# A change to a kernel

A Trainium2 kernel in raw Bass. Each change is traced through the code before it is run; then its result is given, and at the end why.

## The inputs

The reference program's inputs, by name, type and shape:

~~~text
L0_attn_x: float32 [1, 8192, 512]
L0_attn_W_qkv: float32 [512, 1536]
L0_attn_b_qkv: float32 [1536]
L0_attn_W_out: float32 [512, 512]
L0_attn_b_out: float32 [512]
L0_ffn_w_gate: int32 [1536, 512]
L0_ffn_w_up: int32 [1536, 512]
L0_ffn_w_down: int32 [512, 1536]
L0_c: float32 [1, 512]
L0_wmod: float32 [512, 3072]
~~~

## The kernel

This version passes the check below. Parts that the changes do not touch are left out, as marked.

~~~python
from contextlib import ExitStack
import numpy as np
import concourse.bass as bass
from concourse import mybir
F32 = mybir.dt.float32
F32R = mybir.dt.float32r
I32 = mybir.dt.int32
ALU = mybir.AluOpType
ACT = mybir.ActivationFunctionType
AX = mybir.AxisListType
P = 128
L = 8192
D = 512
HID = 1536
E = 32
C = D // P
HB = HID // P
HPC = P // E
GT = 4
GN = GT * P
NG = L // GN
UNITS = 3 * C
EPS_LN = 1e-5
EPS_FEAT = 1e-4
EPS_DEN = 1e-6
Q_SCALE = float(E) ** -0.5
EXACT = 4096.0
SA, CA, SB, CB = range(4)
SA_MOD, CA_MOD, GA_MOD, SB_MOD, CB_MOD, GB_MOD = range(6)
W_SCALE = float(np.float32(1.0 / 127.0))
def wait(eng, sem, value):
    if not isinstance(value, int) or value > 0:
        eng.wait_ge(sem, value)
def groups(eng, first, last, body):
    for g in range(first):
        body(g, g % 2)
    with eng.Fori(first // 2, last // 2) as pair:
        for parity in range(2):
# ... lines 39 to 45 stand in the diff
            return top.enter_context(nc.semaphore(name))
        def sbuf(stack, name, shape, dt=F32):
            return stack.enter_context(nc.sbuf_tensor(name, shape, dt))
        def psum(stack, name, shape):
            return stack.enter_context(nc.psum_tensor(name, shape, F32))
        x_mid = nc.dram_tensor("x_mid", (L, D), F32, kind="Internal").ap()
        gb_dram = nc.dram_tensor("gb_dram", (1, D), F32, kind="Internal").ap()
        ident = sbuf(top, "ident", [P, P])
        mod_col = sbuf(top, "mod_col", [P, 4, C])
        half_neg = sbuf(top, "half_neg", [P, GT])
        wide = sbuf(top, "wide", [1, 1], I32)
        w_hi = sbuf(top, "w_hi", [P, C, 4 * D], F32R)
        w_lo = sbuf(top, "w_lo", [P, C, 4 * D], F32R)
        xt_hi = [sbuf(top, f"xt_hi{i}", [P, C, GN], F32R) for i in range(2)]
        xt_lo = [sbuf(top, f"xt_lo{i}", [P, C, GN], F32R) for i in range(2)]
        with ExitStack() as attn:
            ga_row = sbuf(attn, "ga_row", [P, D])
            gabo_row = sbuf(attn, "gabo_row", [P, D])
            bv_row = sbuf(attn, "bv_row", [P, D])
            qk_bias = sbuf(attn, "qk_bias", [P, 2, C])
            causal = sbuf(attn, "causal", [P, P])
            head_diag = sbuf(attn, "head_diag", [P, P])
            head_ones = sbuf(attn, "head_ones", [P, P], F32R)
            c_col = sbuf(attn, "c_col", [P, C])
            xg = sbuf(attn, "xg", [P, GT, D])
            stats = sbuf(attn, "stats", [P, GT, 6])
            mean_var = sbuf(attn, "mean_var", [P, GT, 2])
            var_eps = sbuf(attn, "var_eps", [P, GT])
# ... lines 74 to 191 stand in the diff
        z_exp = sbuf(s, "z_exp", [P, 2, GN])
        z_relu = sbuf(s, "z_relu", [P, 2, GN])
        xf = sbuf(s, "xf", [P, 2, GN])
        qt = [sbuf(s, f"qt{i}", [P, C, GN]) for i in range(2)]
        kt = [sbuf(s, f"kt{i}", [P, C, GN]) for i in range(2)]
        v = [sbuf(s, f"v{i}", [P, GT, D]) for i in range(2)]
        k_sum = sbuf(s, "k_sum", [P, 2, GN])
        k_past = sbuf(s, "k_past", [P, C])
        prod = sbuf(s, "prod", [P, GN])
        prod_hi = sbuf(s, "prod_hi", [P, GN], F32R)
        prod_lo = sbuf(s, "prod_lo", [P, GN], F32R)
        r_den = [sbuf(s, f"r_den{i}", [P, C, GN]) for i in range(2)]
        probs = sbuf(s, "probs", [P, HPC, C * P])
        kv_diag = sbuf(s, "kv_diag", [P, C, P])
        k_tok = sbuf(s, "k_tok", [P, D])
        a_t = sbuf(s, "a_t", [P, D])
        a_hi = sbuf(s, "a_hi", [P, D], F32R)
        a_lo = sbuf(s, "a_lo", [P, D], F32R)
        x_res = sbuf(s, "x_res", [P, 2, D])
        y = sbuf(s, "y", [P, D])
        ones = sbuf(s, "ones_col", [P, 1])
        most = sbuf(s, "most", [P, 3 * C])
        beyond = sbuf(s, "beyond", [P, 1])
        pj = psum(s, "pj", [P, 2, 512])
        sc = psum(s, "sc", [P, HPC, 512])
        num = psum(s, "num", [P, 512])
        state = psum(s, "state", [P, 512])
# ... lines 219 to 226 stand in the diff
            sem("ffn_w_ready"), sem("most_ready"), sem("beyond_ready"), sem("beyond_ps"), sem("wide_ready"))
        pj_ready, exp_ready, relu_ready, emin_ready, phi_ready = (sem("pj_ready"), sem("exp_ready"), sem("relu_ready"),
                                                                  sem("emin_ready"), sem("phi_ready"))
        v_ready, ksum_ready, prod_ready, prod_hi_ready, prod_lo_ready = (
            sem("v_ready"), sem("ksum_ready"), sem("prod_ready"), sem("prod_hi_ready"), sem("prod_lo_ready"))
        past_ready, gb_ready, gb_saved = sem("past_ready"), sem("gb_ready"), sem("gb_saved")
        den_ps, den_ready, rden_ready = sem("den_ps"), sem("den_ready"), sem("rden_ready")
        sc_ready, probs_ready, late_read = sem("sc_ready"), sem("probs_ready"), sem("late_read")
        num_ready, a_ready, a_hi_ready, a_lo_ready = sem("num_ready"), sem("a_ready"), sem("a_hi_ready"), sem("a_lo_ready")
        kt_ps, ktok_ready, state_ready, kv_ready = sem("kt_ps"), sem("ktok_ready"), sem("state_ready"), sem("kv_ready")
        op_ready, y_gated, xr_ready, y_ready = sem("op_ready"), sem("y_gated"), sem("xr_ready"), sem("y_ready")
        x_groups = x.rearrange("a (g t p) d -> (a g) p t d", t=GT, p=P)
        x_tiles = x.rearrange("a (t p) d -> (a t) p d", p=P)
        mid_tiles = x_mid.rearrange("(t p) d -> t p d", p=P)
        mid_groups = x_mid.rearrange("(g t p) d -> g p t d", t=GT, p=P)
        raw = [buf[:, :, :].rearrange("p c n -> p (c n)")[:, 0:HID].bitcast(I32)
# ... lines 243 to 252 stand in the diff
            return (u % 2, u // 2) if u < 2 * C else (2, u - 2 * C)
        block = s.enter_context(nc.Block())
        @block.sync
        def _(sp):
            def load_group(g):
                wait(sp, xt_ps, C * g)
                sp.dma_start(xg[:, :, :], x_groups[g, :, :, :] if isinstance(g, int) else
                             x_groups[bass.ds(g, 1), :, :, :].rearrange("a p t d -> (a p) t d")).then_inc(x_in, 16)
            def load_residual(tile, slot, uses):
                wait(sp, y_out[slot], 16 * uses)
                sp.dma_start(x_res[:, slot, :], x_tiles[tile, :, :] if isinstance(tile, int) else
                             x_tiles[bass.ds(tile, 1), :, :].rearrange("a p d -> (a p) d")).then_inc(xr_in[slot], 16)
            def store(tile, slot):
                wait(sp, y_ready, tile + 1)
                sp.dma_start(mid_tiles[tile, :, :] if isinstance(tile, int) else
                             mid_tiles[bass.ds(tile, 1), :, :].rearrange("a p d -> (a p) d"),
                             x_res[:, slot, :]).then_inc(y_out[slot], 16)
            def load_piece(i):
                if i == 0:
                    sp.wait_ge(xt_ps, (NG + 1) * C)
                elif i == 1:
                    sp.wait_ge(state_ready, (NG - 1) * GT)
                    sp.wait_ge(a_ready, (NG - 1) * GT)
                wait(sp, most_ready, i - RAW + 1)
                if i - RAW < 2 * C:
                    wait(sp, ffn_w_ready, i - RAW + 1)
# ... lines 279 to 290 stand in the diff
                if not isinstance(g, int) or g + 2 < NG:
                    load_group(g + 2)
                elif g + 2 == NG:
                    sp.wait_ge(y_out[0], 16 * GT // 2)
                    sp.wait_ge(y_out[1], 16 * GT // 2)
                    sp.wait_ge(xt_ps, C * NG)
                    sp.dma_start(xg[:, :, :], mid_groups[0, :, :, :]).then_inc(x_in, 16)
# ... lines 298 to 314 left out
        def _(pool):
            def rstd_of(g):
                wait(pool, var_ready, g + 1)
                pool.tensor_tensor(out=rstd[:, :], in0=var_eps[:, :], in1=half_neg[:, :], op=ALU.pow).then_inc(rstd_ready, 1)
# ... lines 319 to 334 left out
            def a_low(tile):
                wait(pool, a_hi_ready, tile + 1)
                pool.tensor_tensor(out=a_lo[:, :], in0=a_t[:, :], in1=a_hi[:, :].bitcast(F32),
                                   op=ALU.subtract).then_inc(a_lo_ready, 1)
            def add_bias(tile, slot, uses):
                wait(pool, xr_in[slot], 16 * (uses + 1))
                pool.tensor_tensor(out=x_res[:, slot, :], in0=x_res[:, slot, :], in1=gabo_row[:, :],
                                   op=ALU.add).then_inc(xr_ready, 1)
            def residual(tile, slot):
                wait(pool, xr_ready, tile + 1)
                wait(pool, y_gated, tile + 1)
                pool.tensor_tensor(out=x_res[:, slot, :], in0=y[:, :], in1=x_res[:, slot, :],
                                   op=ALU.add).then_inc(y_ready, 1)
            def last_bias(g, t):
                tile = g * GT + t - 1
                if not isinstance(tile, int) or tile >= 0:
                    add_bias(tile, (t + 1) % 2, g * 2 + (t - 1) // 2)
            def last_residual(g, t):
# ... lines 353 to 372 stand in the diff
            def group(g, parity):
                ahead = not isinstance(g, int) or g + 1 < NG
                two_ahead = not isinstance(g, int) or g + 2 <= NG
                n = g + 1
                other = 1 - parity
# ... lines 378 to 422 left out
        def _(act):
            def xt_full(g, c, bank):
                shift, scale = (SB, CB) if isinstance(g, int) and g == NG else (SA, CA)
                wait(act, xt_ps, g * C + c + 1)
                wait(act, xt_lo_done, g * C + c - 1)
                act.activation(xf[:, c % 2, :], bank, ACT.Identity, bias=mod_col[:, shift, c:c + 1],
                               scale=mod_col[:, scale, c:c + 1]).then_inc(xf_ready, 1)
# ... lines 430 to 432 left out
            def exp_relu(g, n):
                kind, c = unit_of(n)
                bias, scale = qk_bias[:, 1 - kind, c:c + 1], (1.0, Q_SCALE)[kind]
# ... lines 436 to 443 left out
            def den_out(g, parity, c, bank):
                wait(act, den_ps, g * C + c + 1)
                act.activation(r_den[parity][:, c, :], bank, ACT.Copy, bias=EPS_DEN).then_inc(den_ready, 1)
            def k_rows(tile):
                wait(act, kt_ps, tile + 1)
                wait(act, state_ready, tile)
                act.activation(k_tok[:, :], turn_bank, ACT.Copy).then_inc(ktok_ready, 1)
            def state_out(tile):
                wait(act, state_ready, tile + 1)
                act.activation(kv_diag[:, :, :].rearrange("p c f -> p (c f)"), state[:, :], ACT.Copy).then_inc(kv_ready, 1)
            def a_high(tile):
                wait(act, a_ready, tile + 1)
                wait(act, op_ready, tile)
                act.activation(a_hi[:, :], a_t[:, :], ACT.Copy).then_inc(a_hi_ready, 1)
            def ffn_weights(t):
                for i in ((0, 1), (2, 3, 4), (5, 6, 7), ())[t]:
                    act.wait_ge(raw_in[i % RAW], 16 * (i // RAW + 1))
                    if i == 0:
# ... lines 462 to 477 stand in the diff
            exp_relu(0, 7)
            den_out(0, 0, 1, num[:, :])
            prod_high(0, 2)
            den_out(0, 0, 2, num[:, :])
            prod_high(0, 3)
            den_out(0, 0, 3, num[:, :])
            for c in range(C):
                xt_full(1, c, sc[:, c, :])
# ... lines 486 to 552 left out
        def _(dve):
            def norm_stats(g):
                wait(dve, x_in, 16 * (g + 1))
                for t in range(GT):
                    ins = dve.bn_stats(stats[:, t, :], xg[:, t, :])
                ins.then_inc(ln_chain, 1)
            def norm_var(g):
                wait(dve, ln_chain, 2 * g + 1)
                wait(dve, xn_ready, g)
                if not isinstance(g, int):
                    dve.sem_inc(dve_passed, 1)
                for t in range(GT):
                    ins = dve.bn_aggr(mean_var[:, t, :], stats[:, t, :])
                ins.then_inc(ln_chain, 1)
                wait(dve, ln_chain, 2 * g + 2)
                dve.tensor_scalar(var_eps[:, :], mean_var[:, :, 1], EPS_LN, None, ALU.add).then_inc(var_ready, 1)
            def norm_x(g):
                wait(dve, rstd_ready, g + 1)
                for t in range(GT):
                    ins = dve.tensor_scalar(xg[:, t, :], xg[:, t, :], mean_var[:, t, 0:1], rstd[:, t:t + 1],
                                            ALU.subtract, ALU.mult)
                ins.then_inc(xn_ready, 1)
# ... lines 575 to 595 left out
            def v_rows(g, parity, t):
                wait(dve, pj_ready, g * UNITS + 2 * C + t + 1)
                dve.tensor_tensor(out=v[parity][:, t, :], in0=pj[:, t % 2, :], in1=bv_row[:, :],
                                  op=ALU.add).then_inc(v_ready, 1)
            def recip(g, parity, c):
                wait(dve, den_ready, g * C + c + 1)
                dve.reciprocal(r_den[parity][:, c, :], r_den[parity][:, c, :]).then_inc(rden_ready, 1)
# ... lines 603 to 616 left out
            def gate_y(tile):
                wait(dve, op_ready, tile + 1)
                wait(dve, y_ready, tile)
                dve.tensor_tensor(out=y[:, :], in0=y_bank, in1=ga_row[:, :],
                                  op=ALU.mult).then_inc(y_gated, 1)
# ... lines 622 to 630 left out
            chain = [0]
            def link(ins):
                chain[0] += 1
                ins.then_inc(late_chain, 1)
                dve.wait_ge(late_chain, chain[0])
# ... lines 636 to 650 stand in the diff
            for n in range(4):
                feature(0, 0, n)
            norm_stats(1)
            norm_var(1)
# ... lines 655 to 677 stand in the diff
            def group(g, parity):
                ahead = not isinstance(g, int) or g + 1 < NG
                two_ahead = not isinstance(g, int) or g + 2 <= NG
                n = g + 1
# ... lines 682 to 684 left out
                if not isinstance(g, int) or g > 0:
                    v_rows(g, parity, 3)
                gate_last(g, 0)
                if ahead:
                    feature(n, other, 0)
                if not isinstance(g, int) or g > 0:
# ... lines 691 to 696 stand in the diff
                if two_ahead:
                    norm_stats(g + 2)
                    norm_var(g + 2)
                if last:
# ... lines 701 to 760 left out
            dve.tensor_scalar(wide[:, :], pj[0:1, 0, 0:1], 0.5, None, ALU.is_gt).then_inc(wide_ready, 1)
            dve.wait_ge(wide_ready, 1)
        @block.tensor
        def _(pe):
            def x_turn(g, c, bank):
                wait(pe, xn_ready, g + 1)
                wait(pe, xf_ready, g * C + c - (C if bank is not x_bank else 0))
                for t in range(GT):
                    mm = pe.transpose(bank[:, t * P:(t + 1) * P], xg[:, t, c * P:(c + 1) * P], ident[:, :])
# ... lines 770 to 776 stand in the diff
                elif u < 2 * C + 2:
                    wait(pe, relu_ready, g * 2 * C + u - 1)
                else:
                    wait(pe, v_ready, g * C + u - 2 * C - 1)
                to = pj[:, u % 2, :]
                passes = [(hi_w, hi_x, k) for hi_w, hi_x in ((1, 1), (1, 0), (0, 1)) for k in range(C)]
# ... lines 783 to 788 stand in the diff
                    else:
                        at = (WK, WQ)[kind] + c * P
                        mm = pe.matmul(to, w[:, k, at:at + P], xt[:, k, :],
                                       start=(i == 0), stop=(i == len(passes) - 1))
                mm.then_inc(pj_ready, 1)
            def denominators(g, c, bank):
                wait(pe, prod_lo_ready, g * C + c + 1)
                wait(pe, den_ready, g * C + c)
                pe.matmul(bank, head_ones[:, :], prod_hi[:, :], start=True, stop=False)
                pe.matmul(bank, head_ones[:, :], prod_lo[:, :], start=False, stop=True).then_inc(den_ps, 1)
            def scores(tile, g, parity, t):
# ... lines 800 to 810 left out
                for c in range(C):
                    for h in range(HPC):
                        rows = slice(h * E, (h + 1) * E)
                        mm = pe.matmul(sc[:, h, c * P:(c + 1) * P], kt[parity][rows, c, cols], qt[parity][rows, c, cols],
                                       start=True, stop=True)
                mm.then_inc(sc_ready, 1)
            def k_turn(tile, parity, t):
                wait(pe, probs_ready, tile * HPC + 2)
                for c in range(C):
                    mm = pe.transpose(turn_bank[:, c * P:(c + 1) * P], kt[parity][:, c, t * P:(t + 1) * P], ident[:, :])
                mm.then_inc(kt_ps, 1)
            def numerators(tile, g, parity, t):
# ... lines 823 to 829 left out
                for c in range(C):
                    for h in range(HPC):
                        f = c * P + h * E
                        mm = pe.matmul(num[h * E:(h + 1) * E, c * P:(c + 1) * P], v[parity][:, t, f:f + E],
                                       probs[:, h, c * P:(c + 1) * P], start=False, stop=(c == C - 1),
                                       skip_group_check=True)
                mm.then_inc(num_ready, 1)
            def add_state(tile, parity, t):
                wait(pe, ktok_ready, tile + 1)
                for c in range(C):
                    for h in range(HPC):
                        f = slice(c * P + h * E, c * P + (h + 1) * E)
                        mm = pe.matmul(state[h * E:(h + 1) * E, f], k_tok[:, f], v[parity][:, t, f],
                                       start=False, stop=False, skip_group_check=True)
                mm.then_inc(state_ready, 1)
            def out_project(tile):
                wait(pe, a_lo_ready, tile + 1)
                if not isinstance(tile, int) or tile + 1 < NG * GT:
                    wait(pe, probs_ready, (tile + 1) * HPC + 1)
                passes = [(a, w, c) for a, w in ((a_hi, w_hi), (a_hi, w_lo), (a_lo, w_hi)) for c in range(C)]
                for i, (a, w, c) in enumerate(passes):
# ... lines 851 to 882 stand in the diff
                scores(tile, g, parity, t)
                if ahead:
                    project(g + 1, 1 - parity, 3 * t)
                if not isinstance(tile, int) or tile > 0:
                    out_project(tile - 1)
                if t == 2 and ahead:
                    wait(pe, probs_ready, tile * HPC + 3)
                    denominators(g + 1, 1, den_bank)
                if t >= 2 and (not isinstance(g, int) or g + 2 <= NG):
                    wait(pe, probs_ready, tile * HPC + 4)
# ... lines 893 to 895 left out
            def rest(g, parity, t):
                tile = g * GT + t
                ahead = not isinstance(g, int) or g + 1 < NG
                if t == 1 and ahead:
                    wait(pe, probs_ready, tile * HPC + 3)
# ... lines 901 to 936 left out
def feed_forward(nc, sem, sbuf, psum, ident, mod_col, half_neg, w_hi, w_lo, xt_hi, xt_lo, wide, gb_dram,
                 w_gate_t, w_up_t, w_down_t, x_mid, out):
    with ExitStack() as s:
        xg = [sbuf(s, f"fx{i}", [P, GT, D]) for i in range(2)]
        xn = sbuf(s, "fxn", [P, GT, D])
        stats = sbuf(s, "fstats", [P, GT, 6])
        mean_var = sbuf(s, "fmean_var", [P, GT, 2])
        var_eps = sbuf(s, "fvar_eps", [P, GT])
        rstd = sbuf(s, "frstd", [P, GT])
# ... lines 946 to 948 left out
        gb_row = sbuf(s, "gb_row", [P, D])
        gate = sbuf(s, "gate", [P, 2, GN])
# ... lines 951 to 957 left out
        x_in, y_out = [sem(f"fx_in{i}") for i in range(2)], [sem(f"fy_out{i}") for i in range(2)]
        ln_chain, var_ready, rstd_ready, xn_ready = (sem("fln_chain"), sem("fvar_ready"), sem("frstd_ready"),
                                                     sem("fxn_ready"))
        xt_ps, xf_ready, xt_hi_done, xt_lo_done = sem("fxt_ps"), sem("fxf_ready"), sem("fxt_hi_done"), sem("fxt_lo_done")
# ... lines 962 to 970 left out
        block = s.enter_context(nc.Block())
        @block.sync
        def _(sp):
            def load(g, parity):
                wait(sp, y_ready, (g - 1) * GT)
                sp.dma_start(xg[parity][:, :, :], mid_groups[g, :, :, :] if isinstance(g, int) else
                             mid_groups[bass.ds(g, 1), :, :, :].rearrange("a p t d -> (a p) t d")).then_inc(x_in[parity], 16)
            sp.dma_start(gb_row[:, :], gb_dram.broadcast_to([P, D])).then_inc(gb_in, 16)
            for j in range(HB):
                wait(sp, wd_ready, j - 1)
                sp.dma_start(down_raw[j % 2], down_chunks[j, :, :]).then_inc(down_in[j % 2], 16)
                if j == 1:
                    load(1, 1)
            load(0, 0)
            def group(g, parity):
                if isinstance(g, int) and g == 0:
                    pass
                elif not isinstance(g, int) or g + 1 < NG:
                    load(g + 1, 1 - parity)
                for t in range(GT):
                    tile = g * GT + t
                    wait(sp, y_ready, tile + 1)
                    sp.dma_start(out_tiles[tile, :, :] if isinstance(tile, int) else
                                 out_tiles[bass.ds(tile, 1), :, :].rearrange("a p d -> (a p) d"),
                                 y[:, t % 2, :]).then_inc(y_out[t % 2], 16)
            groups(sp, 2, NG - 2, group)
            for slot in range(2):
                sp.wait_ge(y_out[slot], 16 * NG * GT // 2)
        @block.gpsimd
        def _(pool):
            def rstd_of(g):
                wait(pool, var_ready, g)
                pool.tensor_tensor(out=rstd[:, :], in0=var_eps[:, :], in1=half_neg[:, :], op=ALU.pow).then_inc(rstd_ready, 1)
            def h_low(g, j):
                wait(pool, h_hi_ready, g * HB + j + 1)
                pool.tensor_tensor(out=h_lo[:, j, :], in0=h[:, j % 2, :], in1=h_hi[:, j, :].bitcast(F32),
                                   op=ALU.subtract).then_inc(h_lo_ready, 1)
            def group(g, parity):
                for j in range(HB):
                    h_low(g, j)
                    if j == 1 and (not isinstance(g, int) or g + 1 < NG):
                        rstd_of(g + 1)
                if isinstance(g, int) and g == 0:
                    pool.wait_ge(x_in[0], 16)
                for t in range(GT):
                    wait(pool, y_gated, g * GT + t + 1)
                    pool.tensor_tensor(out=y[:, t % 2, :], in0=y[:, t % 2, :], in1=xg[parity][:, t, :],
                                       op=ALU.add).then_inc(y_ready, 1)
            groups(pool, 2, NG - 2, group)
# ... lines 1020 to 1073 left out
            def norm_stats(g, parity):
                wait(dve, x_in[parity], 16 * (g // 2 + 1) if isinstance(g, int) else g * 8 + (16 - 8 * parity))
                wait(dve, ln_chain, 2 * (g - 1))
                for t in range(GT):
                    ins = dve.bn_stats(stats[:, t, :], xg[parity][:, t, :])
                ins.then_inc(ln_chain, 1)
                wait(dve, ln_chain, 2 * (g - 1) + 1)
                wait(dve, xn_ready, g - 1)
                if not isinstance(g, int):
                    dve.sem_inc(dve_passed, 1)
                for t in range(GT):
                    ins = dve.bn_aggr(mean_var[:, t, :], stats[:, t, :])
                ins.then_inc(ln_chain, 1)
                wait(dve, ln_chain, 2 * g)
                dve.tensor_scalar(var_eps[:, :], mean_var[:, :, 1], EPS_LN, None, ALU.add).then_inc(var_ready, 1)
            def norm_x(g, parity):
                wait(dve, rstd_ready, g)
                wait(dve, xt_ps, (g - 1) * C)
                for t in range(GT):
                    ins = dve.tensor_scalar(xn[:, t, :], xg[parity][:, t, :], mean_var[:, t, 0:1], rstd[:, t:t + 1],
                                            ALU.subtract, ALU.mult)
                ins.then_inc(xn_ready, 1)
# ... lines 1096 to 1123 left out
        def _(pe):
# ... lines 1125 to 1132 left out
            def all_groups(exact):
                as_ = passes(exact)
                def hidden(g, parity, j, w, bank, done):
                    for i, (xt, k) in enumerate((xt, k) for xt in (xt_hi, xt_lo) for k in range(C)):
                        mm = pe.matmul(gu[:, bank, :], as_(w[:, k, j * P:(j + 1) * P]), as_(xt[parity][:, k, :]),
                                       start=(i == 0), stop=(i == 2 * C - 1))
                    mm.then_inc(done, 1)
                def down(g, t):
                    wait(pe, y_gated, g * GT + t - 1)
                    for j in range(HB):
# ... lines 1143 to 1146 left out
                        for half in (h_hi, h_lo):
                            mm = pe.matmul(dn[:, t % 2, :], as_(half[:, j, t * P:(t + 1) * P]), as_(wd[:, j, :]),
# ... lines 1149 to 1169 left out
_INS = ["L0_attn_x", "L0_attn_W_qkv", "L0_attn_b_qkv", "L0_attn_W_out", "L0_attn_b_out",
        "L0_ffn_w_gate", "L0_ffn_w_up", "L0_ffn_w_down", "L0_c", "L0_wmod"]
_TURNED = ("L0_ffn_w_gate", "L0_ffn_w_up", "L0_ffn_w_down", "L0_c")
def kernel(**inputs):
# ... lines 1174 to 1177 left out
    for name in _INS:
        a = np.asarray(inputs[name])
        if name == "L0_c":
            a = a.reshape(C, P)
# ... lines 1182 to 1187 stand in the diff
    out = nc.dram_tensor("out", (1, L, D), F32, kind="ExternalOutput").ap()
    build(nc, *args, out)
    r = run_bass_kernel_spmd(nc, [arrays], core_ids=[0])
    return r.results[0]["out"]
~~~

## The check

Each version is built for the chip and then run in the instruction-level simulator with its race detector on. The run must end, and the outputs must be finite and agree with the reference within bounds. A version can fail by a data race, a semaphore race, a deadlock, NaN or inf, wrong values, a read of memory that it has not written, or a refusal by the build. The simulator fills memory that was never written with NaN and refuses most reads of bytes that still belong to an earlier tile.

## Change 1, to the kernel above

~~~diff
--- before.py
+++ after.py
@@ -39,7 +39,7 @@
             body(pair * 2 + parity, parity)
     for g in range(last, NG):
         body(g, g % 2)
-def build(nc, x, w_qkv, b_qkv, b_cols, w_out, b_out, w_gate_t, w_up_t, w_down_t, c_vec, w_mod, out):
+def build(nc, x, w_qkv, b_qkv, b_cols, w_out, b_out, w_gate_t, w_up_t, w_down_t, c_vec, c_row, w_mod, w_mod_t, out):
     top = ExitStack()
     with top:
         def sem(name):
@@ -74,118 +74,17 @@
             rstd = sbuf(attn, "rstd", [P, GT])
             norm = (xg, stats, mean_var, var_eps, rstd, sem("x_in"), sem("ln_chain"), sem("var_ready"),
                     sem("rstd_ready"), sem("xn_ready"))
-            setup(nc, sem, sbuf, psum, ident, mod_col, half_neg, w_hi, w_lo, bv_row, qk_bias, causal, head_diag,
-                  head_ones, c_col, norm, x, w_qkv, b_qkv, b_cols, w_out, c_vec, w_mod)
             attention(nc, sem, sbuf, psum, ident, gb_dram, mod_col, half_neg, w_hi, w_lo, xt_hi, xt_lo, ga_row,
-                      gabo_row, bv_row, qk_bias, causal, head_ones, c_col, norm, wide, x, b_out, w_mod,
-                      w_gate_t, w_up_t, w_down_t, x_mid)
+                      gabo_row, bv_row, qk_bias, causal, head_diag, head_ones, c_col, norm, wide, x, w_qkv, b_qkv,
+                      b_cols, w_out, b_out, c_vec, c_row, w_mod, w_mod_t, w_gate_t, w_up_t, w_down_t, x_mid)
         feed_forward(nc, sem, sbuf, psum, ident, mod_col, half_neg, w_hi, w_lo, xt_hi, xt_lo, wide, gb_dram,
                      w_gate_t, w_up_t, w_down_t, x_mid, out)
-def modulation_column(pe, bank, wm, c_col):
-    for c in range(C):
-        for k in range(C):
-            mm = pe.matmul(bank[:, c:c + 1], wm[:, k, c * P:(c + 1) * P], c_col[:, k:k + 1],
-                           start=(k == 0), stop=(k == C - 1))
-    return mm
-def setup(nc, sem, sbuf, psum, ident, mod_col, half_neg, w_hi, w_lo, bv_row, qk_bias, causal, head_diag,
-          head_ones, c_col, norm, x, w_qkv, b_qkv, b_cols, w_out, c_vec, w_mod):
-    xg, stats, mean_var, var_eps, rstd, x_in, ln_chain, var_ready, rstd_ready, xn_ready = norm
-    with ExitStack() as s:
-        w_raw = sbuf(s, "w_raw", [P, C, 4 * D])
-        wm = sbuf(s, "wm", [P, 2, C, D])
-        c_exp = sbuf(s, "c_exp", [P, C])
-        banks = psum(s, "setup_banks", [P, 2, 512])
-        c_in, b_in = sem("c_in"), sem("b_in")
-        w_in = [sem(f"w_in{k}") for k in range(C)]
-        wm_in = [sem(f"wm_in{m}") for m in range(2)]
-        const_done, pool_chain, c_neg_exp = sem("const_done"), sem("pool_chain"), sem("c_neg_exp")
-        dve_chain, c_ready, mod_mm, hi_done = sem("setup_dve_chain"), sem("c_ready"), sem("mod_mm"), sem("hi_done")
-        with nc.Block() as block:
-            @block.sync
-            def _(sp):
-                sp.dma_start(c_col[:, :], c_vec).then_inc(c_in, 16)
-                sp.dma_start(xg[:, :, :], x[0, 0:GN, :].rearrange("(t p) d -> p t d", p=P)).then_inc(x_in, 16)
-                for i, m in enumerate((SA_MOD, CA_MOD)):
-                    sp.dma_start(wm[:, i, :, :],
-                                 w_mod[:, m * D:(m + 1) * D].rearrange("(c p) n -> p c n", p=P)).then_inc(wm_in[i], 16)
-            @block.gpsimd
-            def _(pool):
-                pool.memset(ident[:, :], 0.0).then_inc(pool_chain, 1)
-                pool.memset(causal[:, :], 1.0).then_inc(pool_chain, 1)
-                pool.wait_ge(pool_chain, 2)
-                pool.affine_select(out=ident[:, :], in_=ident[:, :], compare_op=ALU.not_equal, fill=1.0,
-                                   base=0, pattern=[[-1, P]], channel_multiplier=1).then_inc(const_done, 1)
-                pool.affine_select(out=causal[:, :], in_=causal[:, :], compare_op=ALU.is_ge, fill=0.0,
-                                   base=0, pattern=[[1, P]], channel_multiplier=-1).then_inc(const_done, 1)
-                pool.wait_ge(var_ready, 1)
-                pool.tensor_tensor(out=rstd[:, :], in0=var_eps[:, :], in1=half_neg[:, :], op=ALU.pow).then_inc(rstd_ready, 1)
-            @block.scalar
-            def _(act):
-                for k in range(C):
-                    rows = slice(k * P, (k + 1) * P)
-                    act.dma_start(w_raw[:, k, 0:3 * D], w_qkv[rows, :]).then_inc(w_in[k], 16)
-                    act.dma_start(w_raw[:, k, 3 * D:4 * D], w_out[rows, :]).then_inc(w_in[k], 16)
-                act.dma_start(qk_bias[:, :, :].rearrange("p a c -> p (a c)"), b_cols[:, 0:2 * C]).then_inc(b_in, 16)
-                act.dma_start(bv_row[:, :], b_qkv[2 * D:3 * D].rearrange("(a n) -> a n", a=1).broadcast_to([P, D])).then_inc(b_in, 16)
-                act.wait_ge(c_in, 16)
-                act.activation(c_exp[:, :], c_col[:, :], ACT.Exp, scale=-1.0).then_inc(c_neg_exp, 1)
-                for k in range(C):
-                    act.wait_ge(w_in[k], 32)
-                    act.activation(w_hi[:, k, :], w_raw[:, k, :], ACT.Copy).then_inc(hi_done, 1)
-            @block.vector
-            def _(dve):
-                chain = [0]
-                def link(ins):
-                    chain[0] += 1
-                    ins.then_inc(dve_chain, 1)
-                    dve.wait_ge(dve_chain, chain[0])
-                dve.memset(half_neg[:, :], -0.5)
-                link(dve.memset(head_diag[:, :], 0.0))
-                for h in range(HPC):
-                    ins = dve.memset(head_diag[h * E:(h + 1) * E, h * E:(h + 1) * E], 1.0)
-                link(ins)
-                dve.tensor_copy(head_ones[:, :], head_diag[:, :])
-                dve.wait_ge(c_neg_exp, 1)
-                link(dve.tensor_scalar(c_exp[:, :], c_exp[:, :], 1.0, None, ALU.add))
-                link(dve.reciprocal(c_exp[:, :], c_exp[:, :]))
-                dve.tensor_tensor(out=c_col[:, :], in0=c_col[:, :], in1=c_exp[:, :], op=ALU.mult).then_inc(c_ready, 1)
-                dve.wait_ge(x_in, 16)
-                for t in range(GT):
-                    ins = dve.bn_stats(stats[:, t, :], xg[:, t, :])
-                ins.then_inc(ln_chain, 1)
-                dve.wait_ge(ln_chain, 1)
-                for t in range(GT):
-                    ins = dve.bn_aggr(mean_var[:, t, :], stats[:, t, :])
-                ins.then_inc(ln_chain, 1)
-                dve.wait_ge(ln_chain, 2)
-                dve.tensor_scalar(var_eps[:, :], mean_var[:, :, 1], EPS_LN, None, ALU.add).then_inc(var_ready, 1)
-                dve.wait_ge(rstd_ready, 1)
-                for t in range(GT):
-                    ins = dve.tensor_scalar(xg[:, t, :], xg[:, t, :], mean_var[:, t, 0:1], rstd[:, t:t + 1],
-                                            ALU.subtract, ALU.mult)
-                ins.then_inc(xn_ready, 1)
-                dve.wait_ge(mod_mm, 1)
-                dve.tensor_copy(mod_col[:, SA, :], banks[:, 0, 0:C])
-                dve.wait_ge(mod_mm, 2)
-                dve.tensor_scalar(mod_col[:, CA, :], banks[:, 1, 0:C], 1.0, None, ALU.add)
-                dve.wait_ge(b_in, 32)
-                dve.tensor_scalar(qk_bias[:, 0, :], qk_bias[:, 0, :], Q_SCALE, None, ALU.mult)
-                for k in range(C):
-                    dve.wait_ge(hi_done, k + 1)
-                    dve.tensor_tensor(out=w_lo[:, k, :], in0=w_raw[:, k, :], in1=w_hi[:, k, :].bitcast(F32),
-                                      op=ALU.subtract)
-            @block.tensor
-            def _(pe):
-                pe.wait_ge(c_ready, 1)
-                for i in range(2):
-                    pe.wait_ge(wm_in[i], 16)
-                    modulation_column(pe, banks[:, i, :], wm[:, i, :, :], c_col).then_inc(mod_mm, 1)
 def ffn_pieces(w_gate_t, w_up_t, w_down_t):
     pieces = [w[k * P:(k + 1) * P, :] for w in (w_gate_t, w_up_t) for k in range(C)]
     return pieces + [w_down_t[k * 3 * P:(k + 1) * 3 * P, :].rearrange("(h p) n -> p h n", p=P) for k in range(C)]
 def attention(nc, sem, sbuf, psum, ident, gb_dram, mod_col, half_neg, w_hi, w_lo, xt_hi, xt_lo, ga_row,
-              gabo_row, bv_row, qk_bias, causal, head_ones, c_col, norm, wide, x, b_out, w_mod,
-              w_gate_t, w_up_t, w_down_t, x_mid):
+              gabo_row, bv_row, qk_bias, causal, head_diag, head_ones, c_col, norm, wide, x, w_qkv, b_qkv,
+              b_cols, w_out, b_out, c_vec, c_row, w_mod, w_mod_t, w_gate_t, w_up_t, w_down_t, x_mid):
     WQ, WK, WV, WO = 0, D, 2 * D, 3 * D
     xg, stats, mean_var, var_eps, rstd, x_in, ln_chain, var_ready, rstd_ready, xn_ready = norm
     with ExitStack() as s:
@@ -219,8 +118,13 @@
         y_bank, turn_bank, den_bank, x_bank = (sc[:, i, :] for i in range(HPC))
         init_done, pool_passed, dve_passed = sem("init_done"), sem("pool_passed"), sem("dve_passed")
         xr_in, y_out = [sem(f"xr_in{i}") for i in range(2)], [sem(f"y_out{i}") for i in range(2)]
+        c_in, qkb_in, bv_in, w_in, wt_in = (sem("c_in"), sem("qkb_in"), sem("bv_in"), [sem(f"w_in{i}") for i in range(4)],
+                                            [sem(f"wt_in{i}") for i in range(4)])
+        const_done, pool_chain, c_ready, mod_ready, bias_ready = (
+            sem("const_done"), sem("pool_chain"), sem("c_ready"), sem("mod_ready"), sem("bias_ready"))
+        qk_hi, qk_lo, v_hi, v_lo, o_hi, o_lo = (sem("qk_hi"), sem("qk_lo"), sem("v_hi"), sem("v_lo"), sem("o_hi"), sem("o_lo"))
         bo_in, wm_late_in, c_bc_ready, late_mm, late_chain = (
-            sem("bo_in"), [sem(f"wm_late_in{i}") for i in range(4)], sem("c_bc_ready"), sem("late_mm"), sem("late_chain"))
+            sem("bo_in"), [sem(f"wm_late_in{i}") for i in range(2)], sem("c_bc_ready"), sem("late_mm"), sem("late_chain"))
         xt_ps, xf_ready, xt_hi_done, xt_lo_done = sem("xt_ps"), sem("xf_ready"), sem("xt_hi_done"), sem("xt_lo_done")
         raw_in = [sem(f"raw_in{i}") for i in range(5)]
         ffn_w_ready, most_ready, beyond_ready, beyond_ps, wide_ready = (
@@ -243,10 +147,13 @@
                for buf in (xg, qt[0], kt[0], v[0], r_den[0])]
         RAW = len(raw)
         pieces = ffn_pieces(w_gate_t, w_up_t, w_down_t)
-        late = (GA_MOD, SB_MOD, CB_MOD, GB_MOD)
-        wm_late = (v[1], kt[1], qt[1], r_den[1])
-        late_bank = tuple(sc[:, i, :] for i in range(4))
+        raw_qk = [buf[:, :, :].rearrange("p c n -> p (c n)").rearrange("p (k n) -> p k n", k=2) for buf in (kt[1], qt[1])]
+        raw_v, raw_o = v[1], r_den[1]
+        wt_sa, wt_ca, wt_sb, wt_cb = kt[0], qt[0], v[1], r_den[1]
+        wm_late = (kt[1], qt[1])
+        late_bank = tuple(sc[:, i, :] for i in range(2))
         c_bc = k_tok[:, :].rearrange("p (k n) -> p k n", k=C)
+        silu_row, junk = a_t, y
         sign, size, gate, bo_row = (probs[:, i, :] for i in range(4))
         gb_row = bo_row
         def unit_of(u):
@@ -279,12 +186,29 @@
                 src = pieces[i]
                 to = raw[i % RAW] if i < 2 * C else raw[i % RAW].rearrange("p (h n) -> p h n", h=3)
                 sp.dma_start(to, src).then_inc(raw_in[i % RAW], 16)
-            load_group(1)
-            for i, m in enumerate(late):
+            def load_turned(i, m, to):
+                sp.dma_start(to[:, :, :], w_mod_t[m * D:(m + 1) * D, :].rearrange("(c p) k -> p c k", p=P)).then_inc(wt_in[i], 16)
+            def load_rows(i, m):
                 sp.dma_start(wm_late[i][:, :, :],
                              w_mod[:, m * D:(m + 1) * D].rearrange("(c p) n -> p c n", p=P)).then_inc(wm_late_in[i], 16)
-                if i == 0:
-                    sp.dma_start(bo_row, b_out.rearrange("(a n) -> a n", a=1).broadcast_to([P, D])).then_inc(bo_in, 16)
+            sp.dma_start(silu_row[:, :], c_row.broadcast_to([P, D])).then_inc(c_in, 16)
+            sp.dma_start(c_col[:, :], c_vec).then_inc(c_in, 16)
+            load_turned(0, SA_MOD, wt_sa)
+            load_turned(1, CA_MOD, wt_ca)
+            sp.dma_start(qk_bias[:, :, :].rearrange("p a c -> p (a c)"), b_cols[:, 0:2 * C]).then_inc(qkb_in, 16)
+            sp.dma_start(raw_v[:, :, :], w_qkv[:, WV:WV + D].rearrange("(k p) n -> p k n", p=P)).then_inc(w_in[2], 16)
+            sp.dma_start(bv_row[:, :], b_qkv[2 * D:3 * D].rearrange("(a n) -> a n", a=1).broadcast_to([P, D])).then_inc(bv_in, 16)
+            load_group(1)
+            sp.dma_start(bo_row, b_out.rearrange("(a n) -> a n", a=1).broadcast_to([P, D])).then_inc(bo_in, 16)
+            sp.wait_ge(qk_lo, 2)
+            load_rows(0, GA_MOD)
+            sp.wait_ge(qk_lo, 4)
+            load_rows(1, GB_MOD)
+            sp.dma_start(raw_o[:, :, :], w_out.rearrange("(k p) n -> p k n", p=P)).then_inc(w_in[3], 16)
+            sp.wait_ge(v_lo, C)
+            load_turned(2, SB_MOD, wt_sb)
+            sp.wait_ge(o_lo, C)
+            load_turned(3, CB_MOD, wt_cb)
             sp.wait_ge(gb_ready, 1)
             sp.dma_start(gb_dram, gb_row[0:1, :]).then_inc(gb_saved, 16)
             def group(g, parity):
@@ -353,20 +277,38 @@
                 tile = g * GT + t - 1
                 if not isinstance(tile, int) or tile >= 0:
                     residual(tile, (t + 1) % 2)
+            def low_part(raw_w, at, hi_done, lo_done, k):
+                pool.wait_ge(hi_done, k + 1)
+                pool.tensor_tensor(out=w_lo[:, k, at:at + D], in0=raw_w[:, k, :], in1=w_hi[:, k, at:at + D].bitcast(F32),
+                                   op=ALU.subtract).then_inc(lo_done, 1)
+            pool.memset(ident[:, :], 0.0).then_inc(pool_chain, 1)
+            pool.memset(causal[:, :], 1.0).then_inc(pool_chain, 1)
+            pool.wait_ge(pool_chain, 2)
+            pool.affine_select(out=ident[:, :], in_=ident[:, :], compare_op=ALU.not_equal, fill=1.0,
+                               base=0, pattern=[[-1, P]], channel_multiplier=1).then_inc(const_done, 1)
+            pool.affine_select(out=causal[:, :], in_=causal[:, :], compare_op=ALU.is_ge, fill=0.0,
+                               base=0, pattern=[[1, P]], channel_multiplier=-1).then_inc(const_done, 1)
+            rstd_of(0)
+            for k in range(C):
+                low_part(raw_v, WV, v_hi, v_lo, k)
             exp_part(0, 0)
             exp_part(0, 1)
             q_times_sum(0, 0, 0)
+            low_part(raw_o, WO, o_hi, o_lo, 0)
             exp_part(0, 2)
             prod_low(0, 0)
             exp_part(0, 3)
             q_times_sum(0, 0, 1)
+            low_part(raw_o, WO, o_hi, o_lo, 1)
             exp_part(0, 4)
             rstd_of(1)
             exp_part(0, 5)
             prod_low(0, 1)
             q_times_sum(0, 0, 2)
+            low_part(raw_o, WO, o_hi, o_lo, 2)
             exp_part(0, 6)
             exp_part(0, 7)
+            low_part(raw_o, WO, o_hi, o_lo, 3)
             prod_low(0, 2)
             q_times_sum(0, 0, 3)
             prod_low(0, 3)
@@ -462,16 +404,36 @@
                         act.wait_ge(pj_ready, NG * UNITS)
                     act.activation((w_hi if i < C else w_lo)[:, i % C, 0:HID], raw[i % RAW],
                                    ACT.Copy).then_inc(ffn_w_ready, 1)
+            def high_part(raw_w, i, at, hi_done, k):
+                act.wait_ge(w_in[i], 16)
+                act.activation(w_hi[:, k, at:at + D], raw_w[:, k, :], ACT.Copy).then_inc(hi_done, 1)
+            act.dma_start(xg[:, :, :], x_groups[0, :, :, :]).then_inc(x_in, 16)
+            for i in range(2):
+                act.dma_start(raw_qk[i], w_qkv[2 * i * P:2 * (i + 1) * P, 0:2 * D].rearrange("(k p) n -> p k n", p=P)).then_inc(w_in[i], 16)
+            act.wait_ge(c_in, 32)
+            act.activation(silu_row[:, :], silu_row[:, :], ACT.Silu).then_inc(c_ready, 1)
+            act.activation(c_col[:, :], c_col[:, :], ACT.Silu).then_inc(c_ready, 1)
+            for k in range(C):
+                act.wait_ge(w_in[k // 2], 16)
+                act.activation(w_hi[:, k, 0:2 * D], raw_qk[k // 2][:, k % 2, :], ACT.Copy).then_inc(qk_hi, 1)
+            act.wait_ge(mod_ready, 1)
             for c in range(C):
                 xt_full(0, c, sc[:, c, :])
                 xt_high(0, 0, c)
+            for k in range(C):
+                high_part(raw_v, 2, WV, v_hi, k)
+            act.wait_ge(bias_ready, 1)
             exp_relu(0, 0)
             exp_relu(0, 1)
             exp_relu(0, 2)
+            high_part(raw_o, 3, WO, o_hi, 0)
             prod_high(0, 0)
             exp_relu(0, 3)
+            high_part(raw_o, 3, WO, o_hi, 1)
             exp_relu(0, 4)
+            high_part(raw_o, 3, WO, o_hi, 2)
             exp_relu(0, 5)
+            high_part(raw_o, 3, WO, o_hi, 3)
             den_out(0, 0, 0, num[:, :])
             prod_high(0, 1)
             exp_relu(0, 6)
@@ -636,15 +598,42 @@
             def gate_row(i, row):
                 dve.wait_ge(late_mm, i + 1)
                 link(dve.tensor_copy(gate, late_bank[i]))
-                link(dve.tensor_scalar(sign, gate, 0.0, 2.0, ALU.is_ge, ALU.mult))
-                link(dve.tensor_scalar(sign, sign, -1.0, None, ALU.add))
-                link(dve.tensor_scalar(size, gate, -1.0, 0.25, ALU.mult, ALU.max))
-                link(dve.tensor_tensor(out=size, in0=size, in1=gate, op=ALU.max))
-                link(dve.tensor_tensor(out=row, in0=sign, in1=size, op=ALU.mult))
+                dve.sem_inc(late_read, 1)
+                dve.tensor_scalar(sign, gate, 0.0, 2.0, ALU.is_ge, ALU.mult)
+                link(dve.scalar_tensor_tensor(size, gate, -1.0, gate, ALU.mult, ALU.max))
+                link(dve.tensor_scalar(size, size, 0.25, None, ALU.max))
+                link(dve.scalar_tensor_tensor(row, sign, -1.0, size, ALU.add, ALU.mult))
+            def modulation_column(i, wt, row):
+                dve.wait_ge(wt_in[i], 16)
+                for c in range(C):
+                    ins = dve.tensor_tensor_reduce(junk[:, :], wt[:, c, :], silu_row[:, :], 1.0, 0.0, ALU.mult, ALU.add,
+                                                   mod_col[:, row, c:c + 1])
+                    link(ins)
+            dve.memset(half_neg[:, :], -0.5)
+            link(dve.memset(head_diag[:, :], 0.0))
+            for h in range(HPC):
+                ins = dve.memset(head_diag[h * E:(h + 1) * E, h * E:(h + 1) * E], 1.0)
+            link(ins)
+            dve.tensor_copy(head_ones[:, :], head_diag[:, :])
+            dve.memset(ones[:, :], 1.0)
+            dve.memset(kv_diag[:, :, :], 0.0).then_inc(init_done, 1)
+            norm_stats(0)
+            norm_var(0)
+            dve.wait_ge(c_ready, 1)
+            modulation_column(0, wt_sa, SA)
+            norm_x(0)
+            modulation_column(1, wt_ca, CA)
+            dve.tensor_scalar(mod_col[:, CA, :], mod_col[:, CA, :], 1.0, None, ALU.add).then_inc(mod_ready, 1)
+            dve.wait_ge(qkb_in, 16)
+            dve.tensor_scalar(qk_bias[:, 0, :], qk_bias[:, 0, :], Q_SCALE, None, ALU.mult).then_inc(bias_ready, 1)
+            for k in range(C):
+                dve.wait_ge(qk_hi, k + 1)
+                dve.tensor_tensor(out=w_lo[:, k, 0:2 * D], in0=raw_qk[k // 2][:, k % 2, :],
+                                  in1=w_hi[:, k, 0:2 * D].bitcast(F32), op=ALU.subtract).then_inc(qk_lo, 1)
             for c in range(C):
                 xt_low(0, 0, c)
-            dve.memset(ones[:, :], 1.0)
-            dve.memset(kv_diag[:, :, :], 0.0).then_inc(init_done, 1)
+            dve.wait_ge(const_done, 2)
+            dve.wait_ge(c_ready, 2)
             for k in range(C):
                 ins = dve.tensor_scalar(c_bc[:, k, :], causal[:, :], 0.0, c_col[:, k:k + 1], ALU.mult, ALU.add)
             ins.then_inc(c_bc_ready, 1)
@@ -655,23 +644,22 @@
             feature(0, 0, 4)
             gate_row(0, ga_row[:, :])
             feature(0, 0, 5)
+            norm_x(1)
             dve.wait_ge(bo_in, 16)
             link(dve.tensor_tensor(out=gabo_row[:, :], in0=ga_row[:, :], in1=bo_row, op=ALU.mult))
-            norm_x(1)
             feature(0, 0, 6)
-            gate_row(3, gb_row)
+            gate_row(1, gb_row)
             dve.tensor_scalar(gb_row, gb_row, W_SCALE, W_SCALE, ALU.mult, ALU.mult).then_inc(gb_ready, 1)
-            dve.tensor_copy(mod_col[:, SB, :], late_bank[1][:, 0:C])
-            dve.tensor_scalar(mod_col[:, CB, :], late_bank[2][:, 0:C], 1.0, None, ALU.add).then_inc(late_read, 1)
             feature(0, 0, 7)
+            dve.wait_ge(bv_in, 16)
             v_rows(0, 0, 0)
+            modulation_column(2, wt_sb, SB)
+            v_rows(0, 0, 1)
+            modulation_column(3, wt_cb, CB)
+            dve.tensor_scalar(mod_col[:, CB, :], mod_col[:, CB, :], 1.0, None, ALU.add)
+            v_rows(0, 0, 2)
             recip(0, 0, 0)
-            v_rows(0, 0, 1)
-            v_rows(0, 0, 2)
-            recip(0, 0, 1)
             v_rows(0, 0, 3)
-            recip(0, 0, 2)
-            recip(0, 0, 3)
             for c in range(C):
                 xt_low(1, 1, c)
             dve.wait_ge(gb_saved, 16)
@@ -691,6 +679,9 @@
                     recip(g, parity, 3)
                 if last:
                     ffn_sizes((0,))
+                if isinstance(g, int) and g == 0:
+                    for c in range(1, C):
+                        recip(g, parity, c)
                 divide(g * GT, g, parity, 0)
                 if ahead:
                     feature(n, other, 1)
@@ -770,7 +761,8 @@
                 mm.then_inc(xt_ps, 1)
             def project(g, parity, u):
                 kind, c = unit_of(u)
-                if u == 0:
+                first = isinstance(g, int) and g == 0 and u == 0
+                if u == 0 and not first:
                     wait(pe, xt_lo_done, (g + 1) * C)
                 if u < 2:
                     wait(pe, v_ready, (g - 1) * C + 3 + u)
@@ -783,6 +775,13 @@
                 for i, (hi_w, hi_x, k) in enumerate(passes):
                     w = w_hi if hi_w else w_lo
                     xt = (xt_hi if hi_x else xt_lo)[parity]
+                    if first and hi_w and hi_x:
+                        pe.wait_ge(qk_hi, k + 1)
+                        pe.wait_ge(xt_hi_done, k + 1)
+                    elif first and hi_w:
+                        pe.wait_ge(xt_lo_done, k + 1)
+                    elif first:
+                        pe.wait_ge(qk_lo, k + 1)
                     if kind == 2:
                         mm = pe.matmul(to, xt[:, k, c * P:(c + 1) * P], w[:, k, WV:WV + D],
                                        start=(i == 0), stop=(i == len(passes) - 1))
@@ -851,32 +850,33 @@
                     mm = pe.matmul(y_bank, a[:, c * P:(c + 1) * P], w[:, c, WO:WO + D],
                                    start=(i == 0), stop=(i == len(passes) - 1))
                 mm.then_inc(op_ready, 1)
-            def modulation(i):
+            def gate_products(i):
                 pe.wait_ge(wm_late_in[i], 16)
-                pe.wait_ge(xf_ready, i + 1)
-                if i in (0, 3):
-                    pe.wait_ge(c_bc_ready, 1)
-                    for k in range(C):
-                        mm = pe.matmul(late_bank[i], c_bc[:, k, :], wm_late[i][:, k, :],
-                                       start=(k == 0), stop=(k == C - 1))
-                else:
-                    mm = modulation_column(pe, late_bank[i], wm_late[i], c_col)
+                pe.wait_ge(xf_ready, C)
+                pe.wait_ge(c_bc_ready, 1)
+                for k in range(C):
+                    mm = pe.matmul(late_bank[i], c_bc[:, k, :], wm_late[i][:, k, :],
+                                   start=(k == 0), stop=(k == C - 1))
                 mm.then_inc(late_mm, 1)
+            pe.wait_ge(const_done, 1)
             for c in range(C):
                 x_turn(0, c, sc[:, c, :])
             for u in range(UNITS):
+                if u == 2 * C:
+                    pe.wait_ge(v_lo, C)
                 project(0, 0, u)
                 if u == 2:
                     pe.wait_ge(init_done, 1)
                     pe.matmul(state[:, :], kv_diag[:, 0, :], kv_diag[:, :, :].rearrange("p c f -> p (c f)"),
                               start=True, stop=False, skip_group_check=True)
-                if 3 <= u < 7:
-                    modulation(u - 3)
+                if u in (4, 6):
+                    gate_products((u - 4) // 2)
                 if u in (5, 7, 9, 11):
                     denominators(0, (u - 5) // 2, num[:, :])
-            pe.wait_ge(late_read, 1)
+            pe.wait_ge(late_read, 2)
             for c in range(C):
                 x_turn(1, c, sc[:, c, :])
+            pe.wait_ge(o_lo, C)
             def front(g, parity, t):
                 tile = g * GT + t
                 ahead = not isinstance(g, int) or g + 1 < NG
@@ -1182,6 +1182,10 @@
         layouts = [(f"in_{name}", a.T if name in _TURNED else a)]
         if name == "L0_attn_b_qkv":
             layouts.append(("in_b_cols", a.reshape(3 * C, P).T))
+        if name == "L0_c":
+            layouts.append(("in_c_row", a.reshape(1, D)))
+        if name == "L0_wmod":
+            layouts.append(("in_wmod_t", a.T))
         for label, a in layouts:
             arrays[label] = np.ascontiguousarray(a)
             args.append(nc.dram_tensor(label, a.shape, mybir.dt.from_np(a.dtype), kind="ExternalInput").ap())
~~~

### Trace

1. Hunks in order.
 - `build`: gains `c_row`, `w_mod_t`.
 - `setup` goes, with its buffers, two PSUM banks and block-end barrier.
 - `attention`: gets new semaphores, `wm_late_in` falls to two, and new aliases appear: `raw_qk` on kt[1]/qt[1], `raw_v` on v[1], `raw_o` on r_den[1], `wt_*` on kt[0], qt[0], v[1], r_den[1], `silu_row` on a_t, `junk` on y.
 - SP: new loads and waits.
 - Pool: constants, `rstd_of(0)`, `low_part`.
 - ACT: first x load, `Silu`, high parts.
 - DVE: shorter `gate_row`, `modulation_column` by `tensor_tensor_reduce`, group 0 set-up, w_lo for q/k, recips moved into group 0.
 - PE: fine-grained waits for the first projection, `gate_products`, `late_read` 2, `o_lo`.
 - Host: two more layouts.

2. Host arguments. The loop appends in `_INS` order: c_vec, c_row, wmod, wmod_t. `build` takes `c_vec, c_row, w_mod, w_mod_t`. c is (C, P), so c_row is element c*P+p. Row m*D+c*P+p of `a.T` holds the 512 weights of that output, so `wt[:, c, :]` times the broadcast silu row, summed, gives the entry the old matmul gave. Shapes: `raw_qk` views 2048 floats as [2, 1024], and the DMA brings 256 rows by 1024 as [P, 2, 1024]. These agree.

3. Does the removed barrier leave constants unordered?
 - ident: PE has `pe.wait_ge(const_done, 1)`, and the first increment is on the ident select; the second follows on the same Pool queue.
 - The selects read what the memsets wrote, behind `pool_chain` 2. That wait matters, since the Trainium skill (GPSIMD engine) says consecutive Pool instructions are no barrier between cores.
 - causal: DVE waits `const_done` 2 before `c_bc`.
 - half_neg: Pool reads it after `var_ready` 1, which DVE signals after a linked later memset.
 - head_ones: PE reads it only after `prod_lo_ready`, downstream of DVE features issued later.
 - kv_diag: `init_done`.

4. First group's layernorm. ACT loads xg, x_in 16. SP's `load_group(1)` waits xt_ps 4, which needs xn_ready 1, hence stats already read. So the wait for 16 can be met only by the first load. xg is loaded again only after the four `x_turn` calls of group 0 finished. rstd for group 1 waits var_ready 2, behind DVE's wait on xn_ready 1. No stray writer.

5. Silu. `c_in` is shared by two loads and the wait is 32, the full total; the Trainium skill's DMA page makes only the full count meaningful, and this is it. ACT increments c_ready for silu_row, then for c_col; DVE waits 1 before the columns and 2 before c_bc. `ACT.Silu` is an activation the skill lists. a_t is next written by division in group 0, after the last column on DVE.

6. Modulation columns. Each reduction is linked through `late_chain`, so `junk` has no unordered rewrite, and the `+1.0` on CA comes after a completion wait. ACT waits `mod_ready` before `xt_full(0, ...)`. In `attention`, SB and CB are used only for group NG, far downstream of DVE increments that ACT must meet. kt[0] and qt[0] are then rewritten by features; the visible producers are DVE-fed and later.

7. The q/k weights. ACT copies w_hi per k and increments qk_hi; DVE waits qk_hi k+1, subtracts, increments qk_lo. SP waits qk_lo 2 before `load_rows(0)` into kt[1] and 4 before qt[1]; both readers of those halves (ACT through qk_hi, DVE itself) are done. For u=0, PE waits k+1 of qk_hi and xt_hi_done, then xt_lo_done, then qk_lo; pass (0,1) ends with qk_lo 4. Later u follow on the same queue with every count already seen.

8. The v and o weights. Pool's `low_part` waits the hi count, so v_lo 4 covers both readers of v[1]; SP then loads wt_sb there. Likewise o_lo 4 before wt_cb lands in r_den[1]. Next writers: `v_rows(1, ...)` on DVE after the column, and `den_out(1, ...)`, which needs products of group 1 features issued after column 3. PE waits `v_lo` at u=8 and `o_lo` before groups. bv_row has `bv_in`; qk_bias has qkb_in and then `bias_ready`.

9. Could the four engines lock?
 - ACT: after exp_relu(0,2) it waits w_in[3]. SP reaches that load after xt_ps 4 and qk_lo 4, both met earlier.
 - Pool: low 0 wants o_hi 1, which follows exp_relu(0,2); that needs at most feature 0, whose exp_part 0 is already done. Low 1 wants the copy right after exp_relu(0,3), which Pool has asked for by then; low 2 wants the one after exp_relu(0,4), low 3 the one after exp_relu(0,5), and these two precede what Pool has asked for by then.
 - DVE: column 3 wants o_lo 4, after exp_part(0,7), after exp_relu(0,7); feature 7 already precedes. PE u=10 wants v_ready 1, u=11 wants 2; both v_rows precede column 3. Column 2 wants v_lo 4, given before exp_part(0,0).
 - Denominators 2 (at u=9) want prod_lo 3 and den_ready 2; den_out 1 follows PE's u=7. No cycle.
 - SP's gb_ready comes after load_turned(3), but DVE gives it before column 2, and DVE waits gb_saved only later.

10. PSUM. gate_products writes sc banks 0 and 1 after `xf_ready` C, so ACT has read all four. `gate_row` copies the bank, waits for completion by `link`, then `sem_inc(late_read, 1)`. The sequencer-only increment would be early without that wait; with it, PE's `late_read` 2 guards `x_turn(1, ...)`. Denominators use num. Banks: 2+4+1+1 = 8.

11. `gate_row` arithmetic. sign is 2 or 0; size is max(-g, g), then max 0.25; row is (sign - 1)*size, as before. sign is not linked itself, but the linked size operation follows it and another linked one lies between, so its read is two completions later. bo_row is read into gabo by a linked op before gb_row reuses that slot.

12. Moved recips. Only c=0 is done before the loop; c=1..3 stand in group 0 before `divide(g * GT, ...)`. den_ready 4 is given by ACT before its group 1 transposes, so it arrives. Any `recip(1, ...)` call lies in left-out lines; lines 682 to 684 are not printed.

13. Operands. Pool's `low_part` is SBUF only, with an F32R output as prod_lo's form has. DVE's two-input operations start at partition 0, so the Vector page's hang condition on differing quadrants does not arise. No buffer is added; semaphores net about five more.

14. Weighing: no fault was found. The riskiest new access is the reload of v[1] and r_den[1] as wt_sb and wt_cb, closed by `sp.wait_ge(v_lo, C)` and `sp.wait_ge(o_lo, C)`. Doubt is left for unseen waits on `late_read` or `rden_ready`. The forecast is a pass.

Verdict before the run: it passes the check (chance of passing: 84 in 100).

### Result

The version passed the check.

## Why change 1 passed

A near version failed with a semaphore race:

~~~text
SemaphoreRace: DVE (I-1754) waits for semaphore $114 b_in >= 16, which can be met by SP (I-56) (incremented it to 16) and also by SP (I-58) (incremented it to 32): on hardware the wait may pass after either.
~~~

From that version to this one:

~~~diff
--- before.py
+++ after.py
@@ -119,5 +119,5 @@
         init_done, pool_passed, dve_passed = sem("init_done"), sem("pool_passed"), sem("dve_passed")
         xr_in, y_out = [sem(f"xr_in{i}") for i in range(2)], [sem(f"y_out{i}") for i in range(2)]
-        c_in, x_first, b_in, w_in, wt_in = (sem("c_in"), sem("x_first"), sem("b_in"), [sem(f"w_in{i}") for i in range(4)],
+        c_in, qkb_in, bv_in, w_in, wt_in = (sem("c_in"), sem("qkb_in"), sem("bv_in"), [sem(f"w_in{i}") for i in range(4)],
                                             [sem(f"wt_in{i}") for i in range(4)])
         const_done, pool_chain, c_ready, mod_ready, bias_ready = (
@@ -196,7 +196,7 @@
             load_turned(0, SA_MOD, wt_sa)
             load_turned(1, CA_MOD, wt_ca)
-            sp.dma_start(qk_bias[:, :, :].rearrange("p a c -> p (a c)"), b_cols[:, 0:2 * C]).then_inc(b_in, 16)
+            sp.dma_start(qk_bias[:, :, :].rearrange("p a c -> p (a c)"), b_cols[:, 0:2 * C]).then_inc(qkb_in, 16)
             sp.dma_start(raw_v[:, :, :], w_qkv[:, WV:WV + D].rearrange("(k p) n -> p k n", p=P)).then_inc(w_in[2], 16)
-            sp.dma_start(bv_row[:, :], b_qkv[2 * D:3 * D].rearrange("(a n) -> a n", a=1).broadcast_to([P, D])).then_inc(b_in, 16)
+            sp.dma_start(bv_row[:, :], b_qkv[2 * D:3 * D].rearrange("(a n) -> a n", a=1).broadcast_to([P, D])).then_inc(bv_in, 16)
             load_group(1)
             sp.dma_start(bo_row, b_out.rearrange("(a n) -> a n", a=1).broadcast_to([P, D])).then_inc(bo_in, 16)
@@ -625,5 +625,5 @@
             modulation_column(1, wt_ca, CA)
             dve.tensor_scalar(mod_col[:, CA, :], mod_col[:, CA, :], 1.0, None, ALU.add).then_inc(mod_ready, 1)
-            dve.wait_ge(b_in, 16)
+            dve.wait_ge(qkb_in, 16)
             dve.tensor_scalar(qk_bias[:, 0, :], qk_bias[:, 0, :], Q_SCALE, None, ALU.mult).then_inc(bias_ready, 1)
             for k in range(C):
@@ -652,5 +652,5 @@
             dve.tensor_scalar(gb_row, gb_row, W_SCALE, W_SCALE, ALU.mult, ALU.mult).then_inc(gb_ready, 1)
             feature(0, 0, 7)
-            dve.wait_ge(b_in, 32)
+            dve.wait_ge(bv_in, 16)
             v_rows(0, 0, 0)
             modulation_column(2, wt_sb, SB)
~~~

The place where the near version broke was the bias loading. The removed `setup` had both loads, `qk_bias` and `bv_row`, increment `b_in`, and DVE waited once with `dve.wait_ge(b_in, 32)`, the total of both, before scaling `qk_bias`. The change needs `qk_bias` early and `bv_row` much later, so it has two waits.

The near version kept one semaphore for both. Its `dve.wait_ge(b_in, 16)` before `qk_bias[:, 0, :]` is scaled is I-1754, the only wait on `b_in` at 16. The message says I-56 or I-58 can meet that wait; these are the `qk_bias` and `bv_row` loads, the only two that increment `b_in`. Both loads are issued by SP, yet the Trainium skill's DMA page says DMAs on one queue are not ordered in completion and that only the full count shows data landed. With two loads in flight on one semaphore, 16 could come from `bv_row`, or partly from each.

This version gives each load its own semaphore: `qkb_in` and `bv_in`, each incremented by one DMA and waited on at 16. Then 16 is the full count of a known load. The diff also drops `x_first`, which no other line of the diff uses. The deciding rule is in the message, and the DMA page supports it. A chip run of either version: not run.

The trace in hindsight. The forecast was right. One statement of step 12 is false: not every `recip(1, ...)` call lies in left-out lines, since `recip(g, parity, 3)` under `g > 0` is printed in the diff. In step 3 the reason given for the `pool_chain` wait does not apply: the skill's rule is about partitions that a different core wrote, and here the memsets and selects cover the same partitions from partition 0, so each core reads what it wrote itself. Neither changes the verdict. The deciding point is the clause in step 8, "bv_row has `bv_in`; qk_bias has qkb_in": true, but it does not say why one shared semaphore would fail. Step 5 states the needed rule for `c_in`, where the wait of 32 is the total of two loads. Step 9 on exp_part and step 5 on the division rested partly on left-out lines; the trace admitted that only for steps 12 and 14. The pass settles, in the simulator, the doubt about unseen waits on `late_read` or `rden_ready`.

To carry over. When one wait for the total of several DMA loads is split into earlier and later waits, check that each load a partial wait does not count either increments another semaphore or is ordered after that wait or after the increments it counts; issue order on the queue does not fix which load counts first.
